# Edge pass: storing the per-tile running state to DRAM in sixteen-tile parts instead of whole chunks

A Trainium2 kernel in raw Bass, reviewed for correctness before it was run.

## The reference

~~~python
import numpy as np
import jax
import jax.numpy as jnp
def _softmax(x, axis=-1):
    return jax.nn.softmax(x, axis=axis)
def _gelu(x):
    return jax.nn.gelu(x, approximate=True)
def _silu(x):
    return jax.nn.silu(x)
def _sigmoid(x):
    return jax.nn.sigmoid(x)
def _layernorm(x, axis=-1, eps=1e-05):
    m = jnp.mean(x, axis=axis, keepdims=True)
    v = jnp.var(x, axis=axis, keepdims=True)
    return (x - m) / jnp.sqrt(v + eps)
def _scatter_add(tgt, idx, src, axis=0):
    return tgt.at[idx].add(src)
def _segment_sum(src, seg, n):
    return jax.ops.segment_sum(src, seg, n)
kernel_name = 'mk_gnn_preln_d1_gnn_r8_719f78'
def setup_inputs(seed: int=0):
    np.random.seed(seed)
    _w = jnp.asarray
    def _rec_inputs():
        import jax
        import jax.numpy as jnp
        _gk = jax.random.key(seed)
        x = -0.000202 + 1 * jax.random.normal(jax.random.fold_in(_gk, 1), (12500, 128), jnp.float32)
        _s = jax.random.randint(jax.random.fold_in(_gk, 2), (100000,), 0, 12500, jnp.int32)
        _d = jax.random.randint(jax.random.fold_in(_gk, 3), (100000,), 0, 12500, jnp.int32)
        _loop = jnp.arange(12500, dtype=jnp.int32)
        src = jnp.concatenate([_s, _d, _loop])
        dst = jnp.concatenate([_d, _s, _loop])
        _o = jnp.argsort(dst, stable=True)
        src = src[_o]
        dst = dst[_o]
        edge_attr_128 = -8.513e-05 + 0.999844 * jax.random.normal(jax.random.fold_in(_gk, 12), (212500, 128), jnp.float32)
        edge_weight1 = jax.random.uniform(jax.random.fold_in(_gk, 13), (212500, 1), jnp.float32, 0.0, 0.999998)
        return (x, src, dst, edge_attr_128, edge_weight1)
    x, src, dst, edge_attr_128, edge_weight1 = _rec_inputs()
    def _L0_gnn_setup():
        import jax, jax.numpy as jnp
        import numpy as np
        import math
        NUM_HEADS = 8
        HEAD_DIM = 16
        SCALE = 1.0 / math.sqrt(HEAD_DIM)
        def _segment_softmax(logits, seg, num):
            m = jax.ops.segment_max(logits, seg, num_segments=num)
            m = jax.lax.stop_gradient(jnp.where(jnp.isfinite(m), m, 0.0))
            e = jnp.exp(logits - m[seg])
            den = jax.ops.segment_sum(e, seg, num_segments=num)
            den = jnp.where(den == 0, 1.0, den)
            return e / den[seg]
        key = jax.random.key(seed)
        ks = jax.random.split(key, 9)
        N, E, F = (6250, 80000, 128)
        node_h = jax.random.normal(ks[0], (N, F), jnp.float32)
        edge_h = jax.random.normal(ks[1], (E, F), jnp.float32)
        distance = jax.random.uniform(ks[2], (E, 1), jnp.float32, minval=0.1, maxval=1.0)
        src = jax.random.randint(ks[3], (E,), 0, N, jnp.int32)
        dst = jax.random.randint(ks[4], (E,), 0, N, jnp.int32)
        def lin(k):
            kw, kb = jax.random.split(k)
            W = jax.random.normal(kw, (F, F), jnp.float32) / math.sqrt(F)
            b = jax.random.normal(kb, (F,), jnp.float32) * 0.02
            return (W, b)
        Wq, bq = lin(ks[5])
        Wk, bk = lin(ks[6])
        Wv, bv = lin(ks[7])
        Wo, bo = lin(ks[8])
        lam = jnp.array(1.0, jnp.float32)
        return dict(node_h=node_h, edge_h=edge_h, distance=distance, Wq=Wq, bq=bq, Wk=Wk, bk=bk, Wv=Wv, bv=bv, Wo=Wo, bo=bo, lam=lam, src=src, dst=dst)
    _L0_gnn_all = _L0_gnn_setup()
    _L0_gnn_in = {k: v for k, v in _L0_gnn_all.items() if k in ('Wq', 'bq', 'Wk', 'bk', 'Wv', 'bv', 'Wo', 'bo', 'lam')}
    del _L0_gnn_all
    return {'x': x, 'src': src, 'dst': dst, 'edge_attr_128': edge_attr_128, 'edge_weight1': edge_weight1, 'L0_gnn_Wq': _L0_gnn_in['Wq'], 'L0_gnn_bq': _L0_gnn_in['bq'], 'L0_gnn_Wk': _L0_gnn_in['Wk'], 'L0_gnn_bk': _L0_gnn_in['bk'], 'L0_gnn_Wv': _L0_gnn_in['Wv'], 'L0_gnn_bv': _L0_gnn_in['bv'], 'L0_gnn_Wo': _L0_gnn_in['Wo'], 'L0_gnn_bo': _L0_gnn_in['bo'], 'L0_gnn_lam': _L0_gnn_in['lam']}
def reference(x, src, dst, edge_attr_128, edge_weight1, L0_gnn_Wq, L0_gnn_bq, L0_gnn_Wk, L0_gnn_bk, L0_gnn_Wv, L0_gnn_bv, L0_gnn_Wo, L0_gnn_bo, L0_gnn_lam):
    import jax
    import jax.numpy as jnp
    def _L0_gnn_ref(node_h, edge_h, distance, Wq, bq, Wk, bk, Wv, bv, Wo, bo, lam, src, dst):
        import jax, jax.numpy as jnp
        import numpy as np
        import math
        NUM_HEADS = 8
        HEAD_DIM = 16
        SCALE = 1.0 / math.sqrt(HEAD_DIM)
        def _segment_softmax(logits, seg, num):
            m = jax.ops.segment_max(logits, seg, num_segments=num)
            m = jax.lax.stop_gradient(jnp.where(jnp.isfinite(m), m, 0.0))
            e = jnp.exp(logits - m[seg])
            den = jax.ops.segment_sum(e, seg, num_segments=num)
            den = jnp.where(den == 0, 1.0, den)
            return e / den[seg]
        N = node_h.shape[0]
        q = (node_h @ Wq.T + bq).reshape(N, NUM_HEADS, HEAD_DIM)
        k = (edge_h @ Wk.T + bk).reshape(-1, NUM_HEADS, HEAD_DIM)
        v = (node_h @ Wv.T + bv).reshape(N, NUM_HEADS, HEAD_DIM)
        qs, qd = (q[src], q[dst])
        in_m = jnp.sum(qs * k, axis=-1)
        out_m = jnp.sum(qd * k, axis=-1)
        diag_m = jnp.sum(qs * qd, axis=-1)
        att = jnp.power(distance, lam)
        score = (_segment_softmax(in_m * SCALE, dst, N) + _segment_softmax(out_m * SCALE, dst, N) + _segment_softmax(diag_m * SCALE, dst, N)) * att
        h = jax.ops.segment_sum(score[..., None] * v[dst], dst, num_segments=N)
        h = h.reshape(N, NUM_HEADS * HEAD_DIM)
        out = h @ Wo.T + bo
        return jax.nn.leaky_relu(out, negative_slope=0.1)
    h = jnp.maximum(_layernorm(x, axis=-1), 0.0)
    x = x + _L0_gnn_ref(h, edge_attr_128, edge_weight1, L0_gnn_Wq, L0_gnn_bq, L0_gnn_Wk, L0_gnn_bk, L0_gnn_Wv, L0_gnn_bv, L0_gnn_Wo, L0_gnn_bo, L0_gnn_lam, src, dst)
    return x
_drawn_inputs = setup_inputs
def setup_inputs(seed=0):
    import zlib
    import numpy as np
    out = dict(_drawn_inputs(seed))
    spreads = {}
    factors = {'L0_gnn_bq': 40.855, 'L0_gnn_bk': 64.0, 'L0_gnn_bv': 3.508, 'L0_gnn_bo': 5.336}
    for name, (base, spread) in spreads.items():
        noise = np.random.default_rng([zlib.crc32(name.encode()), seed]).standard_normal(out[name].shape)
        drawn = base * np.exp(spread * noise) if base else spread * noise
        out[name] = jnp.asarray(drawn.astype(out[name].dtype))
    for name, factor in factors.items():
        out[name] = (out[name] * factor).astype(out[name].dtype)
    return out
~~~

## The kernel before

This version passed the check below.

Parts that the change does not touch are left out, as marked.

~~~python
from contextlib import ExitStack
import concourse.bass as bass
from concourse import mybir
ALU = mybir.AluOpType
ACT = mybir.ActivationFunctionType
AX_X = mybir.AxisListType.X
F32 = mybir.dt.float32
I32 = mybir.dt.int32
BF16 = mybir.dt.bfloat16
P = 128
N, E, F = 12500, 212500, 128
H, D = 8, 16
SCALE = 1.0 / D ** 0.5
EPS = 1e-5
SLOPE = 0.1
NT = -(-N // P)
NPAD = P * NT
HALF = NT // 14
NSTEP = NT // HALF
NCH = -(-E // (P * P))
T = NCH * P
EPAD = P * T
SUP = 16
NSUP = P // SUP
GRP = 4
NG = SUP // GRP
CH = 3 * H
CPS = CH // NSUP
W1 = P + 1
ROW = 3 * CH
BIG = 2.0 ** 100
NN = NT + 1
NCOL = NCH * NSUP
LB = 11
NB = NN // LB
TINY = 2.0 ** -63
assert NCOL >= NN and NB * LB == NN and NB % 2
def need(eng, sem, n):
    if not isinstance(n, int) or n > 0:
        eng.wait_ge(sem, n)
def gnn_kernel(nc, x, idx, dst_rows, dst_prev, dst_first, ea, dist, wqvT, bqv, wkT, bk, woT, bo, lam, ident_in,
               iota_in, square_in, out):
    q_tab = nc.dram_tensor("q_tab", (NPAD + P, F), F32, kind="Internal").ap()
    near_tab = nc.dram_tensor("near_tab", (3, EPAD), BF16, kind="Internal").ap()
    v_tab = nc.dram_tensor("v_tab", (NPAD, F), F32, kind="Internal").ap()
    state = nc.dram_tensor("state", (EPAD, ROW), F32, kind="Internal").ap()
# ... lines 47 to 49 left out
    out_v = out.rearrange("(p t) f -> p (t f)", p=P)
    state_v = state.rearrange("(p t) r -> p (t r)", p=P)
    with ExitStack() as ctx:
        def sb(name, shape, dt=F32):
            return ctx.enter_context(nc.sbuf_tensor(name, shape, dt))
        def sem(name):
            return ctx.enter_context(nc.semaphore(name))
# ... lines 57 to 61 left out
        first_f = sb("first_f", [P, T])
        nid = sb("nid", [P, NCOL + 1])
        nidh = sb("nidh", [P, NCOL])
        pen = sb("pen", [P, T], BF16)
        att = sb("att", [P, T])
# ... lines 67 to 71 left out
        node_pass(nc, locals())
        rows = sb("rows", [P, 2, P, ROW])
        edge_pass(nc, locals(), rows)
        finish_runs(nc, locals(), rows)
        out_pass(nc, locals())
def node_pass(nc, env):
# ... lines 78 to 82 left out
    NLOAD = 9
    with ExitStack() as ctx:
        def sb(name, shape, dt=F32):
            return ctx.enter_context(nc.sbuf_tensor(name, shape, dt))
        def psum(name, shape):
            return ctx.enter_context(nc.psum_tensor(name, shape, F32))
        def sem(name):
            return ctx.enter_context(nc.semaphore(name))
# ... lines 91 to 156 left out
        def _(sp):
# ... lines 158 to 169 left out
            def step_pair(w):
                for b in range(2):
                    k = 2 * w + b
                    need(sp, h_ready, k - 1)
                    sp.dma_start(xs[:, b, :, :], x_v[:, bass.ds(k * HALF * F, HALF * F)]).then_inc(x_in[b], 16)
            def store_pair(w):
                for b in range(2):
                    k = 2 * w + b
                    sp.wait_ge(qv_copied, k + 1)
                    sp.dma_start(q_v[:, bass.ds(k * HALF * F, HALF * F)], qs[:, b, :, :]).then_inc(q_out[b], 16)
                    sp.dma_start(v_v[:, bass.ds(k * HALF * F, HALF * F)], vs[:, b, :, :]).then_inc(q_out[b], 16)
            step_pair(0)
            with sp.Fori(1, NSTEP // 2) as w:
                step_pair(w)
                store_pair(w - 1)
# ... lines 185 to 201 left out
        def _(act):
# ... lines 203 to 212 left out
            act.wait_ge(made, 2)
            with act.Fori(0, NSTEP // 2) as w:
                for b in range(2):
                    node_step(2 * w + b, b)
# ... lines 217 to 221 left out
        def _(pe):
            def node_step(k, b):
                pe.wait_ge(h_ready, k + 1)
                need(pe, hT_copied, k)
                for j in range(HALF):
                    t = nc.tensor.transpose(hT_ps[:, j, :], hb[:, b, j, :], ident[:, :])
                t.then_inc(hT_ready, 1)
                pe.wait_ge(hT_copied, k + 1)
                need(pe, qv_copied, k)
                for j in range(HALF):
                    m = nc.tensor.matmul(qv_ps[:, j, :], hT[:, b, j, :], wqv_sb[:, :], start=True, stop=True)
# ... lines 233 to 235 left out
            node_step(1, 1)
            with pe.Fori(1, NSTEP // 2) as w:
                for b in range(2):
                    node_step(2 * w + b, b)
        @block.vector
        def _(dve):
# ... lines 242 to 260 left out
            def take_qv(k, w, b):
                dve.wait_ge(qv_ready, k + 1)
                need(dve, q_out[b], 32 * w)
                for o, c0 in ((qs, 0), (vs, F)):
                    c = nc.vector.tensor_tensor(o[:, b, :, :], qv_ps[:, 0:HALF, c0:c0 + F],
# ... lines 266 to 275 left out
            dve.wait_ge(consts, 16 * NLOAD)
            nc.vector.tensor_scalar(nidh[:, :], nid[:, 0:NCOL], 0.5, None, ALU.add).then_inc(step, 1)
            dve.wait_ge(dst_in, 32)
            nc.vector.tensor_copy(dst_f[:, :], dst_i[:, 0, :]).then_inc(step, 1)
# ... lines 280 to 297 left out
            nc.vector.scalar_tensor_tensor(out=whole_pen[:, :], in0=nfirst[:, 2:3], scalar=BIG, in1=cont_pen[:, :],
                                           op0=ALU.mult, op1=ALU.add).then_inc(step, 1)
            nc.vector.tensor_tensor(nfirst[:, 3:4], nfirst[:, 0:1], nid[:, NCOL:NCOL + 1], ALU.add).then_inc(step, 1)
            dve.wait_ge(step, 14)
            nc.vector.tensor_copy(fix_i[:, :], nfirst[:, 3:4]).then_inc(step, 1)
            pair(0)
            with dve.Fori(1, NSTEP // 2) as w:
                pair(w)
            nc.vector.tensor_copy(bk_parts[:, 0, :], bk_f[:, :]).then_inc(step, 1)
# ... lines 307 to 315 left out
            nc.vector.tensor_tensor(rel[:, :].rearrange("p (c i) -> p c i", i=P),
                                    dst_f[:, :].rearrange("p (c i) -> p c i", i=P),
                                    dst_f[:, ::P].unsqueeze(2).to_broadcast([P, NCH, P]), ALU.subtract
                                    ).then_inc(step, 1)
            dve.wait_ge(step, 20)
# ... lines 321 to 335 left out
def edge_pass(nc, env, rows):
    ident, wk_sb, bk3_sb, ones3_sb, square_sb, first_f, nid, nidh = (env[k] for k in (
        "ident", "wk_sb", "bk3_sb", "ones3_sb", "square_sb", "first_f", "nid", "nidh"))
    pen, att, last_i, has = (env[k] for k in ("pen", "att", "last_i", "has"))
    q_tab, idx, ea, state_v, near_tab, dst_rows = (env[k] for k in (
        "q_tab", "idx", "ea", "state_v", "near_tab", "dst_rows"))
    dst_first = env["dst_first"]
    near_v = near_tab.rearrange("j (p t) -> j p t", p=P)
    with ExitStack() as ctx:
        def sb(name, shape, dt=F32):
            return ctx.enter_context(nc.sbuf_tensor(name, shape, dt))
        def psum(name, shape):
            return ctx.enter_context(nc.psum_tensor(name, shape, F32))
        def sem(name):
            return ctx.enter_context(nc.semaphore(name))
        ea_sb = sb("ea_sb", [P, 2, SUP * P])
        bases = sb("bases", [1, 2, P], I32)
        idx_sb = sb("idx_sb", [P, 2, SUP], I32)
        near_sb = sb("near_sb", [5, 2, SUP * P], BF16)
        window = sb("window", [P, NG, GRP, F])
        onehot = sb("onehot", [P, 2, GRP * P])
# ... lines 357 to 365 left out
        sign_out = sb("sign_out", [P, T], BF16)
        signs = sb("signs", [P, NCOL])
        tile_f = sb("tile_f", [P, NN])
        tile_i = sb("tile_i", [P, NN], I32)
# ... lines 370 to 398 left out
        sums_ready = sem("sums_ready")
        rows_ready = sem("rows_ready")
        rows_out = sem("rows_out")
        ones_ready = sem("ones_ready")
        pool_turns = sem("pool_turns1")
# ... lines 404 to 411 left out
        def over_chunks(eng, pair):
            for c in range(3):
                pair(c, 0)
                with eng.Fori(1, NSUP // 2) as h:
                    pair(c, h)
            with eng.Fori(3, NCH) as c:
                pair(c, 0)
                with eng.Fori(1, NSUP // 2) as h:
                    pair(c, h)
        def scanned(c, h, b):
            if isinstance(c, int) and isinstance(h, int) and (c - 1) * NSUP + 2 * h + b < 1:
                return None
            return None if isinstance(c, int) and c == 0 else (c - 1) * NSUP + 2 * h + b - 1
        @block.sync
        def _(sp):
            def load_bases(c):
                sp.dma_start(bases[0:1, bass.ds(c % 2, 1), :].rearrange("p a n -> p (a n)"),
                             dst_first[:, bass.ds(c * P, P)]).then_inc(bases_in, 16)
            def pair(c, h):
                if isinstance(h, int):
                    sp.wait_ge(bases_in, 16 * (c + 1))
                    if not isinstance(c, int) or c > 0:
                        load_bases(c + 1)
                for b in range(2):
                    u = c * NSUP + 2 * h + b
                    need(sp, prods_ready, NG * (u - 1))
                    sp.dma_start(idx_sb[:, b, :], idx[bass.ds(u, 1), :, :].rearrange("a p n -> (a p) n")
                                 ).then_inc(idx_in[b], 16)
                    sp.dma_start(near_sb[0:3, b, :].rearrange("j (r i) -> j r i", r=SUP),
                                 near_v[:, bass.ds((2 * h + b) * SUP, SUP), bass.ds(c * P, P)]
                                 ).then_inc(near_in[b], 16)
                    sp.dma_start(ea_sb[:, b, :], ea[bass.ds(u, 1), :, :].rearrange("a p n -> (a p) n")
                                 ).then_inc(ea_in[b], 16)
                    for g in range(NG):
                        _, base = nc.values_load_multi_w_load_instructions(
                            bases[0:1, bass.ds(c % 2, 1), bass.ds((2 * h + b) * SUP + g * GRP, GRP)].rearrange(
                                "p a n -> p (a n)"), engines=(mybir.EngineType.SP,),
                            min_val=0, max_val=N, skip_runtime_bounds_check_because="dst is a node's number")
                        need(sp, prods_ready, NG * (u - 1) + g + 1)
                        for j in range(GRP):
                            sp.dma_start(window[:, g, j, :], q_tab[bass.ds(base[j], P), :]
                                         ).then_inc(window_in[g], 16)
            sp.wait_ge(ones_ready, 1)
# ... lines 455 to 457 left out
            over_chunks(sp, pair)
            sp.wait_ge(bases_in, 16 * (NCH + 1))
        @block.gpsimd
        def _(pool):
            def pair(c, h):
                for b in range(2):
                    w = c * (NSUP // 2) + h
                    u = 2 * w + b
                    pool.wait_ge(idx_in[b], 16 * (w + 1))
                    for g in range(NG):
                        need(pool, prods_ready, NG * (u - 1) + g + 1)
                        pool.sem_inc(pool_turns, 1)
                        for j in range(GRP):
# ... lines 471 to 476 left out
            def batch(m, b):
                pool.wait_ge(batch_ready, m + 1)
                pool.sem_inc(pool_turns, 1)
                for j in range(LB):
                    pool.indirect_dma_start(out=rows_i[:, b, j * P:(j + 1) * P], out_offset=None, in_=dst_rows,
                                            in_offset=bass.IndirectOffsetOnAxis(ap=tile_b[:, b, j:j + 1], axis=0)
                                            ).then_inc(rows_in[b], 16)
            with pool.Fori(0, NB // 2) as m:
                batch(2 * m, 0)
                batch(2 * m + 1, 1)
            batch(NB - 1, 0)
        @block.tensor
        def _(pe):
            def squares(n, w, b, g):
                if g == 0:
                    pe.wait_ge(near_in[b], 16 * (w + 1))
                need(pe, onehot_ready, n - 1)
                nc.tensor.matmul(sq_ps[:, g % 2, :], square_sb[:, :], near_sb[:, b, g * GRP * P:(g + 1) * GRP * P],
                                 start=True, stop=True).then_inc(squares_ready, 1)
            def keys(n, w, b, g):
                if g == 0:
                    pe.wait_ge(ea_in[b], 16 * (w + 1))
                need(pe, prods_ready, n - 1)
                nc.tensor.matmul(k_ps[:, g % 2, :], ones3_sb[:, :], bk3_sb[:, :], start=True, stop=False,
                                 skip_group_check=True)
                for j in range(GRP):
                    t = g * GRP + j
                    m = nc.tensor.matmul(k_ps[:, g % 2, j * F:(j + 1) * F], ea_sb[:, b, t * P:(t + 1) * P],
                                         wk_sb[:, :], start=False, stop=True, skip_group_check=True)
                m.then_inc(k_ready, 1)
            def pick(n, u, g):
                pe.wait_ge(window_in[g], 16 * GRP * (u + 1))
                need(pe, qd_copied, n - 1)
                pe.wait_ge(onehot_ready, n + 1)
                for j in range(GRP):
                    m = nc.tensor.matmul(qd_ps[:, g % 2, j * F:(j + 1) * F], onehot[:, g % 2, j * P:(j + 1) * P],
                                         window[:, g, j, :], start=True, stop=True)
                m.then_inc(qd_ready, 1)
            def turn(v):
                pe.wait_ge(staged_ready, v + 1)
                for j in range(CPS):
                    t = nc.tensor.transpose(t_ps[:, j, :], staged[:, j, :], ident[:, :])
                t.then_inc(turned, 1)
            def pair(c, h):
                for b in range(2):
                    w = c * (NSUP // 2) + h
                    u = 2 * w + b
                    n = NG * u
                    squares(n, w, b, 0)
                    for g in range(NG):
                        if g + 1 < NG:
                            squares(n + g + 1, w, b, g + 1)
                        keys(n + g, w, b, g)
                        pick(n + g, u, g)
                        if g == 0 and scanned(c, h, b) is not None:
                            turn(scanned(c, h, b))
            over_chunks(pe, pair)
            with pe.Fori(NCOL - NSUP - 1, NCOL) as v:
                turn(v)
        @block.scalar
        def _(act):
            def pick_mask(n, g):
                act.wait_ge(squares_ready, n + 1)
                need(act, qd_ready, n - 1)
                nc.scalar.activation(onehot[:, g % 2, :], sq_ps[:, g % 2, :], ACT.Relu, bias=1.0, scale=-1.0
                                     ).then_inc(onehot_ready, 1)
            def take_qd(n, u, g):
                act.wait_ge(qd_ready, n + 1)
                need(act, prods_ready, n - NG + 1)
                nc.scalar.copy(qpair[:, g, 1, :], qd_ps[:, g % 2, :]).then_inc(qd_copied, 1)
            def count_tiles(u):
                need(act, signs_ready, u)
                nc.scalar.activation(sign_out[:, :], first_f[:, :], ACT.Sign, bias=nidh[:, bass.ds(u, 1)],
                                     scale=-1.0, accum_out=signs[:, bass.ds(u, 1)]).then_inc(signs_ready, 1)
            def stage(v):
                c, s = v // NSUP, v % NSUP
                act.wait_ge(logits_ready, NG * NSUP * (c + 1))
                nc.scalar.copy(staged[:, :, :],
                               logits[:, bass.ds(c % 2, 1), bass.ds(s * CPS, CPS), :].rearrange(
                                   "p a c i -> p (a c) i")).then_inc(staged_ready, 1)
                nc.scalar.copy(pen3[:, :, 1:W1],
                               pen[:, None, bass.ds(c * P, P)].to_broadcast([P, CPS, P]))
                act.wait_ge(rows_ready, v + 1)
                nc.scalar.copy(terms[:, 1:4, :, 0:1].rearrange("p k c o -> p k (c o)"),
                               rows[:, bass.ds((c + 1) % 2, 1), P - 1, :].rearrange("p a (k c) -> p (a k) c", k=3)[
                                   :, :, bass.ds(s * CPS, CPS)])
            def take_turned(v):
                act.wait_ge(turned, v + 1)
                nc.scalar.copy(terms[:, 1, :, 1:W1], t_ps[:, 0:CPS, :]).then_inc(terms_ready, 1)
            def exps(v):
                act.wait_ge(diffs_ready, v + 1)
                nc.scalar.activation(terms[:, 0:3:2, :, 1:W1], diffs[:, :, :, :], ACT.Exp, scale=SCALE
                                     ).then_inc(exps_ready, 1)
            def take_sums(v):
                c, s = v // NSUP, v % NSUP
                act.wait_ge(sums_ready, v + 1)
                nc.scalar.copy(
                    rows[:, bass.ds(c % 2, 1), :, :].rearrange("p a i (k c) -> p (a k) c i", k=3)[
                        :, :, bass.ds(s * CPS, CPS), :],
                    sums[:, :, :, 1:W1]).then_inc(rows_ready, 1)
            def pair(c, h):
                for b in range(2):
                    u = c * NSUP + 2 * h + b
                    v = scanned(c, h, b)
                    n = NG * u
                    pick_mask(n, 0)
                    pick_mask(n + 1, 1)
                    if v is not None:
                        stage(v)
                    take_qd(n, u, 0)
                    if v is not None:
                        take_turned(v)
                    pick_mask(n + 2, 2)
                    take_qd(n + 1, u, 1)
                    if v is not None:
                        exps(v)
                    pick_mask(n + 3, 3)
                    take_qd(n + 2, u, 2)
                    count_tiles(u)
                    take_qd(n + 3, u, 3)
                    if v is not None:
                        take_sums(v)
                        if isinstance(h, int) and b == 0:
                            store(c - 2)
            def store(c):
                act.wait_ge(rows_ready, NSUP * (c + 1) + 1)
                need(act, rows_out, 16 * c)
                act.dma_start(state_v[:, bass.ds(c * P * ROW, P * ROW)],
                              rows[:, bass.ds(c % 2, 1), :, :].rearrange("p a i r -> p (a i r)")
                              ).then_inc(rows_out, 16)
            def unit(v):
                stage(v)
                take_turned(v)
                exps(v)
                take_sums(v)
            act.wait_ge(ones_ready, 3)
            over_chunks(act, pair)
            unit(NCOL - NSUP - 1)
            store(NCH - 2)
            with act.Fori(NCOL - NSUP, NCOL) as v:
                unit(v)
            store(NCH - 1)
            act.wait_ge(rows_out, 16 * NCH)
        @block.vector
        def _(dve):
            nc.vector.memset(near_sb[:, :, :], 1.0).then_inc(ones_ready, 1)
            nc.vector.memset(rows[:, 1, P - 1, 0:CH], -BIG)
            nc.vector.memset(rows[:, 1, P - 1, CH:ROW], 0.0).then_inc(rows_ready, 1)
            nc.vector.memset(pen3[:, :, 0:1], -BIG).then_inc(ones_ready, 1)
            nc.vector.memset(terms[:, 0, :, 0:1], 0.0).then_inc(ones_ready, 1)
            def products(c, h, b, g):
                u = c * NSUP + 2 * h + b
                n = NG * u + g
                dve.wait_ge(q_in[g], 16 * GRP * (u + 1))
                need(dve, logits_ready, n - 1)
                dve.wait_ge(k_ready, n + 1)
                dve.wait_ge(qd_copied, n + 1)
                nc.vector.tensor_tensor(prod[:, g % 2, 0:2, :],
                                        k_ps[:, g % 2, :].unsqueeze(1).to_broadcast([P, 2, GRP * F]),
                                        qpair[:, g, :, :], ALU.mult)
                nc.vector.tensor_tensor(prod[:, g % 2, 2, :], qpair[:, g, 0, :], qpair[:, g, 1, :], ALU.mult
                                        ).then_inc(prods_ready, 1)
            def logits_of(c, h, b, g):
                dve.wait_ge(prods_ready, NG * (c * NSUP + 2 * h + b) + g + 1)
                if isinstance(h, int) and h + b + g == 0 and (not isinstance(c, int) or c > 1):
                    dve.wait_ge(staged_ready, NSUP * (c - 1))
                o = logits[:, bass.ds(c % 2, 1), :, bass.ds((2 * h + b) * SUP + g * GRP, GRP)].rearrange(
                    "p o (a c) r -> p (o a) r c", a=3)
                nc.vector.tensor_reduce(o, prod[:, g % 2, :, :].rearrange("p a (r c d) -> p a r c d", r=GRP, d=D),
                                        AX_X, ALU.add).then_inc(logits_ready, 1)
            def running_max(v):
                dve.wait_ge(rows_ready, v + 1)
                dve.wait_ge(terms_ready, v + 1)
                nc.vector.tensor_tensor_scan(sums[:, 0, :, :].rearrange("p c i -> p (c i)"),
                                             pen3[:, :, :].rearrange("p c i -> p (c i)"),
                                             terms[:, 1, :, :].rearrange("p c i -> p (c i)"), -BIG, ALU.add, ALU.max
                                             ).then_inc(max_ready, 1)
                dve.wait_ge(max_ready, v + 1)
                nc.vector.tensor_tensor(shifted[:, :, :], sums[:, 0, :, 0:P], pen3[:, :, 1:W1], ALU.add
                                        ).then_inc(shift_ready, 1)
                nc.vector.tensor_tensor(diffs[:, 1, :, :], terms[:, 1, :, 1:W1], sums[:, 0, :, 1:W1], ALU.subtract)
                dve.wait_ge(shift_ready, v + 1)
                nc.vector.tensor_tensor(diffs[:, 0, :, :], shifted[:, :, :], sums[:, 0, :, 1:W1], ALU.subtract
                                        ).then_inc(diffs_ready, 1)
            def running_sums(v):
                dve.wait_ge(exps_ready, v + 1)
                nc.vector.tensor_tensor(terms[:, 3, :, 1:W1], terms[:, 2, :, 1:W1],
                                        att[:, None, bass.ds(v // NSUP * P, P)].to_broadcast([P, CPS, P]), ALU.mult
                                        ).then_inc(weighted_ready, 1)
                dve.wait_ge(weighted_ready, v + 1)
                for k in (1, 2):
                    s = nc.vector.tensor_tensor_scan(sums[:, k, :, :].rearrange("p c i -> p (c i)"),
                                                     terms[:, 0, :, :].rearrange("p c i -> p (c i)"),
                                                     terms[:, k + 1, :, :].rearrange("p c i -> p (c i)"), 0.0,
                                                     ALU.mult, ALU.add)
                s.then_inc(sums_ready, 1)
            def pair(c, h):
                for b in range(2):
                    v = scanned(c, h, b)
                    for g in range(NG):
                        products(c, h, b, g)
                        if g > 0:
                            logits_of(c, h, b, g - 1)
                        elif b > 0:
                            logits_of(c, h, b - 1, NG - 1)
                        if v is not None and g == 0:
                            running_max(v)
                        if v is not None and g == 2:
                            running_sums(v)
                logits_of(c, h, 1, NG - 1)
            over_chunks(dve, pair)
            dve.wait_ge(signs_ready, NCOL)
            nc.vector.tensor_scalar(last_f[:, :], signs[:, 0:NN], 0.5, T // 2 - 1.0, ALU.mult, ALU.add
                                    ).then_inc(step, 1)
            dve.wait_ge(step, 1)
            nc.vector.tensor_scalar(tile_f[:, :], last_f[:, :], 0.0, None, ALU.max).then_inc(step, 1)
            dve.wait_ge(step, 2)
            nc.vector.tensor_copy(tile_i[:, :], tile_f[:, :]).then_inc(step, 1)
            dve.wait_ge(step, 3)
            def hand_over(m, b):
                nc.vector.tensor_copy(tile_b[:, b, :], tile_i[:, bass.ds(m * LB, LB)]).then_inc(batch_ready, 1)
            hand_over(0, 0)
            hand_over(1, 1)
            with dve.Fori(NCOL - NSUP - 1, NCOL) as v:
                running_max(v)
                running_sums(v)
            le = prod[:, 0, 0:3, :].rearrange("p a n -> p (a n)")[:, 0:LB * P].rearrange("p (l i) -> p l i", i=P)
            def count(m, b, done):
                dve.wait_ge(rows_in[b], done)
                need(dve, rows_used, m)
                nc.vector.tensor_tensor(le, rows_i[:, b, :].rearrange("p (l i) -> p l i", i=P),
                                        nid[:, bass.ds(m * LB, LB)].unsqueeze(2).to_broadcast([P, LB, P]), ALU.is_le
                                        ).then_inc(le_ready, 1)
                dve.wait_ge(le_ready, m + 1)
                nc.vector.tensor_reduce(cnt[:, bass.ds(m * LB, LB)], le, AX_X, ALU.add).then_inc(rows_used, 1)
            def two_counts(m):
                for b in range(2):
                    count(2 * m + b, b, 16 * LB * (m + 1))
                    hand_over(2 * m + b + 2, b)
            dve.wait_ge(logits_ready, NG * NCOL)
            two_counts(0)
            with dve.Fori(1, NB // 2 - 1) as m:
                two_counts(m)
            count(NB - 3, 0, 16 * LB * (NB // 2))
# ... lines 721 to 729 left out
def finish_runs(nc, env, rows):
    ident, fix_i, whole_pen, cont_pen, state = (env[k] for k in (
        "ident", "fix_i", "whole_pen", "cont_pen", "state"))
    with ExitStack() as ctx:
        def sb(name, shape, dt=F32):
            return ctx.enter_context(nc.sbuf_tensor(name, shape, dt))
        def psum(name, shape):
            return ctx.enter_context(nc.psum_tensor(name, shape, F32))
        def sem(name):
            return ctx.enter_context(nc.semaphore(name))
# ... lines 740 to 750 left out
        cfac = sb("cfac", [P, 2, CH])
        part = sb("part", [P, 2, 2, CH])
        fixed = sb("fixed", [P, 3, CH])
        ends_ps = psum("ends_ps", [P, 2, 4, P])
# ... lines 755 to 779 left out
        def _(pe):
            for k in range(3):
                nc.tensor.transpose(ends_ps[0:CH, 0, k, :], rows[:, (NCH - 1) % 2, P - 1, k * CH:(k + 1) * CH], ident[:, :])
            pe.wait_ge(pens_ready, 2)
            nc.tensor.transpose(ends_ps[0:CH, 1, 0, :], pens[:, 0, :], ident[:, :])
# ... lines 785 to 796 left out
        def _(dve):
# ... lines 798 to 836 left out
            for k in range(2):
                nc.vector.tensor_tensor(part[:, k, 0, :], carry[:, 1 + k, :], cfac[:, 0, :], ALU.mult)
                m = nc.vector.tensor_tensor(part[:, k, 1, :], fix[:, 1 + k, :], cfac[:, 1, :], ALU.mult)
            m.then_inc(dve_step, 1)
            dve.wait_ge(dve_step, 8)
            nc.vector.tensor_copy(fixed[:, 0, :], best[:, :])
            nc.vector.tensor_tensor(fixed[:, 1:3, :], part[:, :, 0, :], part[:, :, 1, :], ALU.add
                                    ).then_inc(fixed_ready, 1)
def out_pass(nc, env):
    ident, last_i, has, state, x_v, v_v, out_v = (env[k] for k in (
        "ident", "last_i", "has", "state", "x_v", "v_v", "out_v"))
    with ExitStack() as ctx:
        def sb(name, shape, dt=F32):
            return ctx.enter_context(nc.sbuf_tensor(name, shape, dt))
        def psum(name, shape):
            return ctx.enter_context(nc.psum_tensor(name, shape, F32))
        def sem(name):
            return ctx.enter_context(nc.semaphore(name))
# ... lines 855 to 887 left out
        def _(sp):
            def load(w):
                for b in range(2):
                    k = 2 * w + b
                    need(sp, res_ready, k - 1)
                    sp.dma_start(xs[:, b, :, :], x_v[:, bass.ds(k * HALF * F, HALF * F)]).then_inc(in_sem[b], 16)
                    sp.dma_start(vs[:, b, :, :], v_v[:, bass.ds(k * HALF * F, HALF * F)]).then_inc(in_sem[b], 16)
            sp.dma_start(wo_sb[:, :], env["woT"]).then_inc(wo_in, 16)
            sp.dma_start(bo_sb[:, :], env["bo"].to_broadcast([P, F])).then_inc(wo_in, 16)
            load(0)
            with sp.Fori(1, NSTEP // 2) as w:
                load(w)
        @block.gpsimd
        def _(pool):
            with pool.Fori(0, NSTEP // 2) as w:
                for b in range(2):
                    pool.wait_ge(batch_ready, 2 * w + b + 1)
# ... lines 905 to 911 left out
        def _(pe):
# ... lines 913 to 917 left out
            def project(k, b):
                pe.wait_ge(hvT_copied, k + 1)
                need(pe, z_step, k - 1)
                for j in range(HALF):
                    m = nc.tensor.matmul(z_ps[:, b, j, :], hvT[:, b, j, :], wo_sb[:, :], start=True, stop=True)
# ... lines 923 to 927 left out
            project(1, 1)
            with pe.Fori(1, NSTEP // 2) as w:
                for b in range(2):
                    turn(2 * w + b, b)
                    project(2 * w + b, b)
        @block.scalar
        def _(act):
            def copy(k, b):
                act.wait_ge(hvT_ready, k + 1)
                nc.scalar.copy(hvT[:, b, :, :], hT_ps[:, b, 0:HALF, :]).then_inc(hvT_copied, 1)
            def store(k, b):
                act.wait_ge(res_ready, k + 1)
                act.dma_start(out_v[:, bass.ds(k * HALF * F, HALF * F)], res[:, b, :, :]).then_inc(res_out[b], 16)
            copy(0, 0)
            copy(1, 1)
            store(0, 0)
            with act.Fori(1, NSTEP // 2) as w:
                copy(2 * w, 0)
                store(2 * w - 1, 1)
                copy(2 * w + 1, 1)
                store(2 * w, 0)
            store(NSTEP - 1, 1)
            for b in range(2):
                act.wait_ge(res_out[b], 16 * (NSTEP // 2))
        @block.vector
        def _(dve):
            def hand_over(k, b):
                nc.vector.tensor_copy(last_b[:, b, :], last_i[:, bass.ds(k * HALF + 1, HALF)]
                                      ).then_inc(batch_ready, 1)
            def scores(k, w, b):
# ... lines 958 to 966 left out
                nc.vector.tensor_tensor(score_m[:, :, :], score[:, :, :],
                                        has[:, bass.ds(k * HALF, HALF)].unsqueeze(2).to_broadcast([P, HALF, H]),
                                        ALU.mult).then_inc(step[3], 1)
                dve.wait_ge(step[3], k + 1)
# ... lines 971 to 976 left out
            def finish(k, w, b):
# ... lines 978 to 983 left out
                dve.wait_ge(y_step, k + 1)
                need(dve, res_out[b], 16 * w)
                nc.vector.tensor_tensor(res[:, b, :, :], y[:, :, :], xs[:, b, :, :], ALU.add).then_inc(res_ready, 1)
            dve.wait_ge(wo_in, 32)
# ... lines 988 to 993 left out
            finish(0, 0, 0)
            with dve.Fori(1, NSTEP // 2 - 1) as w:
                scores(2 * w, w, 0)
                hand_over(2 * w + 2, 0)
# ... lines 998 to 1006 left out
def kernel(**inputs):
    import ml_dtypes
    import numpy as np
    import concourse.bacc as bacc
    from concourse.bass_utils import run_bass_kernel_spmd
    def padded(a, rows, value):
        tail = np.full((rows - a.shape[0],) + a.shape[1:], value, a.dtype)
        return np.concatenate([a, tail])
    g = {k: np.asarray(v) for k, v in inputs.items()}
# ... lines 1016 to 1019 left out
    def by_tile(a):
        return a.reshape(NSUP, SUP, NCH, P).transpose(2, 0, 3, 1).reshape(NCH * NSUP, P, SUP)
    ea = padded(g["edge_attr_128"], EPAD, 0).reshape(NSUP, SUP, NCH, P, F).transpose(2, 0, 4, 1, 3)
    arrays = {
        "x": padded(g["x"], NPAD, 0),
        "idx": by_tile(src),
        "dst_rows": dst.reshape(P * NCH, P),
        "dst_prev": before.reshape(P, T),
        "dst_first": padded(dst[::P].reshape(P, NCH).T.reshape(NCH * P), (NCH + 2) * P, N).reshape(1, (NCH + 2) * P),
        "ea": ea.reshape(NCH * NSUP, F, SUP * P),
        "dist": padded(g["edge_weight1"], EPAD, 1).reshape(P, T),
        "wqvT": np.concatenate([g["L0_gnn_Wq"].T, g["L0_gnn_Wv"].T], axis=1),
# ... lines 1032 to 1037 left out
        "ident": np.eye(P, dtype=np.float32),
        "iota": np.concatenate([np.arange(P)[:, None] * NT + np.arange(-1, NCOL - 1)[None, :],
                                np.arange(P)[:, None] * T - 1], axis=1).astype(np.float32),
        "square": np.stack([one, one, -2 * one * at, at * at // 256 * 256, at * at % 256]).astype(ml_dtypes.bfloat16),
# ... lines 1042 to 1044 left out
    for name, a in arrays.items():
        a = np.ascontiguousarray(a)
        feeds[f"in_{name}"] = a
        args.append(nc.dram_tensor(f"in_{name}", a.shape, mybir.dt.from_np(a.dtype), kind="ExternalInput").ap())
    args.append(nc.dram_tensor("out_0", (NPAD, F), F32, kind="ExternalOutput").ap())
# ... lines 1050 to 1053 left out
~~~

## The change

The scalar engine used to write each finished chunk of `rows` to `state` in one large transfer as soon as its eighth unit was done. The change spreads that traffic: after each unit `v`, one sixteen-tile part of the previous chunk is stored, so eight smaller transfers ride along with the next chunk's eight units. Each store waits for the one before it. The last chunk has no later units to ride with and is still written whole at the end.

~~~diff
--- before.py
+++ after.py
@@ -595,29 +595,32 @@
                     count_tiles(u)
                     take_qd(n + 3, u, 3)
                     if v is not None:
                         take_sums(v)
-                        if isinstance(h, int) and b == 0:
-                            store(c - 2)
-            def store(c):
+                        if not isinstance(c, int) or c > 2 or (c == 2 and (not isinstance(h, int) or b > 0)):
+                            store(v - NSUP)
+            def store(m):
+                c, part = m // NSUP, m % NSUP
                 act.wait_ge(rows_ready, NSUP * (c + 1) + 1)
-                need(act, rows_out, 16 * c)
-                act.dma_start(state_v[:, bass.ds(c * P * ROW, P * ROW)],
-                              rows[:, bass.ds(c % 2, 1), :, :].rearrange("p a i r -> p (a i r)")
+                need(act, rows_out, 16 * m)
+                act.dma_start(state_v[:, bass.ds((c * P + part * SUP) * ROW, SUP * ROW)],
+                              rows[:, bass.ds(c % 2, 1), bass.ds(part * SUP, SUP), :].rearrange("p a i r -> p (a i r)")
                               ).then_inc(rows_out, 16)
             def unit(v):
                 stage(v)
                 take_turned(v)
                 exps(v)
                 take_sums(v)
             act.wait_ge(ones_ready, 3)
             over_chunks(act, pair)
-            unit(NCOL - NSUP - 1)
-            store(NCH - 2)
-            with act.Fori(NCOL - NSUP, NCOL) as v:
+            with act.Fori(NCOL - NSUP - 1, NCOL) as v:
                 unit(v)
-            store(NCH - 1)
-            act.wait_ge(rows_out, 16 * NCH)
+                store(v - NSUP)
+            act.wait_ge(rows_ready, NCOL + 1)
+            act.wait_ge(rows_out, 16 * (NCOL - NSUP))
+            act.dma_start(state_v[:, (NCH - 1) * P * ROW:NCH * P * ROW],
+                          rows[:, (NCH - 1) % 2, :, :].rearrange("p i r -> p (i r)")).then_inc(rows_out, 16)
+            act.wait_ge(rows_out, 16 * (NCOL - NSUP + 1))
         @block.vector
         def _(dve):
             nc.vector.memset(near_sb[:, :, :], 1.0).then_inc(ones_ready, 1)
             nc.vector.memset(rows[:, 1, P - 1, 0:CH], -BIG)
~~~

## The check

The check is the build for the chip, then a run in the instruction-level simulator with its race detector on. The run must end, and the outputs must be finite and agree with the reference within bounds. The ways it can end:

A. it passes
B. a data race: two accesses to the same memory (SBUF, PSUM or DRAM) that nothing orders, a PSUM bank conflict among them
C. a semaphore race: a wait that different increments can meet, or an increment or clear that is not ordered with a wait and can change what the wait sees
D. deadlock or hang: instructions wait on each other for ever, whether the build finds the cycle, the simulator stops, or the run times out
E. NaN or inf turns up in an output or on the way
F. wrong values: finite, but they differ from the reference by more than the check allows
G. a read of memory that was never written or still holds another tile's data, or an access out of bounds
H. the build refuses the kernel: no space, an operand or instruction that the hardware rules do not allow, or a check of the builder such as low-precision accumulation
I. the chip stops the program with an error

## The review, before the run

Constants: NCH = 13, NSUP = 8, SUP = 16, NCOL = 104, ROW = 72. `rows` is [P, 2, P, ROW], with the half chosen by the parity of the chunk.

**`rows`, store against the next writer.** ACT writes `rows` in `take_sums(v)`. It fills half `(v // 8) % 2`, three channels of each of the three quantities, over all 128 tile positions. In `edge_pass` the readers are the store DMA and `stage`.

In the old code, `store(c)` was issued after the last unit of chunk c. The next writer of that half is chunk c+2. Before it came `store(c+1)` with `need(act, rows_out, 16 * c)` evaluated at c+1, so the earlier store had landed by then.

In the new code, `store(v - NSUP)` follows `take_sums(v)`. Its wait `need(act, rows_out, 16 * m)` proves only that stores 0 to m-1 are done. The first crossing works out as follows:
- v = 15 (c = 3, h = 0, b = 0) issues `store(7)`: chunk 0, part 7, reading `rows[:, 0, 112:128, :]`. It waits for `rows_out >= 112`, which covers parts 0 to 6.
- v = 16 (b = 1) belongs to chunk 2, half 0. ACT runs `stage(16)`, `take_turned`, `exps` and `take_sums(16)`. Their waits are on `logits_ready`, `rows_ready`, `turned`, `diffs_ready` and `sums_ready`.
- `take_sums(16)` writes half 0, positions 0 to 127, channels 0 to 2 of each quantity. That includes positions 112 to 127.
- `rows_out >= 128`, which would show part 7 landed, is first waited for in `store(8)`, after that write.

So part 7's read and `take_sums(16)`'s write overlap in bytes with no semaphore between them. Program order on ACT covers only the issue of the DMA. The Trainium skill (DMA: Bandwidth & Descriptors) names the completion semaphore as the ordering an author has. No wait on `rows_out` stands between the two.

The pattern repeats at v = 24, 32 and so on up to 96. In the tail loop `store(87)` (chunk 10, half 0) is followed by `take_sums(96)` (chunk 12, half 0).

A part is 128 × 16 × 72 × 4 = 590 KB, a few microseconds, while a unit spans many instructions. The values would therefore probably come out right, but timing is not an order.

**Other parts.** Parts 0 to 6 of chunk c are known complete at `store(8c + 7)`, before the half is reused. While they fly, ACT writes the other half. `stage` only reads the stored half, so read meets read.

**Store source.** `act.wait_ge(rows_ready, NSUP * (c + 1) + 1)` includes the initial memset's increment, so all eight units of chunk c are in before any part is read. Safe.

**`rows_out` counts.** c = 2, h = 0, b = 0 gives v = 7 and is excluded; b = 1 gives `store(0)`. The paired loops end at v = 94 with `store(86)`. The tail v = 95 to 103 gives `store(87)` to `store(95)`. That makes 96 part stores, matching `16 * (NCOL - NSUP)`, and one more gives `16 * (NCOL - NSUP + 1)`. At most one store is in flight, so no wait can be met by the wrong increment. Safe.

**End.** `act.wait_ge(rows_ready, NCOL + 1)` is 105 = 1 + 104. The last chunk is stored whole and waited for before `finish_runs`. Safe.

**Layout and bounds.** `(c * P + part * SUP) * ROW` with 1152 elements matches the slice of `rows`. The largest start plus length stays inside T × ROW. The size-one `a` axis merged over a partial slice has a precedent in `bases[...].rearrange("p a n -> p (a n)")`. Register division and modulo of `v` were already used in `stage`.

**Deadlock.** Each store waits only on earlier stores and on units already computed. None seen.

**Numerics.** The same values go to the same addresses; no arithmetic changes.

The place that deserves the least trust is the handover from part 7 of chunk c to the first `take_sums` of chunk c+2.

Chances: A 11%, B 82%, C 2%, D 1%, E 0.5%, F 1%, G 0.5%, H 1.5%, I 0.5%.

Forecast: B

## The result

The version failed with a data race.

~~~text
RaceCondition: Single-core race (core 0)
WRITE(rows) without proper synchronization with prior op READ(rows) that updates rows_out to 128, but this WRITE only waited on rows_out >= 112. The prior op is SDMA packets on HWDGE queue of Activation (qActDynamicHW) engines 0,1,2,3,4,5,6,7,8,9,10,11,12,13,14,15 (#7 on engine 0).
Prior Instruction I-6364 : ACT DMACopy out=[dt.float32@state_set:R[Activation_tmp_6352][[119808, 128], [1, 1152]], R64[Activation_bcreg1_lo:Activation_bcreg1_hi]] in=[dt.float32@rows_set:R[Activation_tmp_6362][[18432, 128], [1, 1152]], R64[Activation_bcreg1_lo:Activation_bcreg1_hi]] queue=qActDynamicHW mode=Copy oob_is_err=True cce_op=AluOpType.bypass single_packet=False ant_dge_precooked=True  update:S[rows_out]+=16
Current Instruction I-6455 : ACT TensorCopy out=[dt.float32@rows_set:R[Activation_tmp_6460][[18432, 128], [24, 3], [1, 3], [72, 128]]] in=[dt.float32@sums_set+1:[[1161, 128], [129, 9], [1, 128]]]  update:S[rows_ready]++1
Prior Instruction Traceback:
  File
~~~

## The repair

A later version passed the same check. Against the failing version:

~~~diff
--- before.py
+++ after.py
@@ -589,32 +589,35 @@
                     pick_mask(n + 2, 2)
                     take_qd(n + 1, u, 1)
                     if v is not None:
                         exps(v)
                     pick_mask(n + 3, 3)
                     take_qd(n + 2, u, 2)
                     count_tiles(u)
                     take_qd(n + 3, u, 3)
                     if v is not None:
-                        take_sums(v)
                         if not isinstance(c, int) or c > 2 or (c == 2 and (not isinstance(h, int) or b > 0)):
+                            need(act, rows_out, 16 * (v - NSUP))
+                            take_sums(v)
                             store(v - NSUP)
+                        else:
+                            take_sums(v)
             def store(m):
                 c, part = m // NSUP, m % NSUP
                 act.wait_ge(rows_ready, NSUP * (c + 1) + 1)
-                need(act, rows_out, 16 * m)
                 act.dma_start(state_v[:, bass.ds((c * P + part * SUP) * ROW, SUP * ROW)],
                               rows[:, bass.ds(c % 2, 1), bass.ds(part * SUP, SUP), :].rearrange("p a i r -> p (a i r)")
                               ).then_inc(rows_out, 16)
             def unit(v):
                 stage(v)
                 take_turned(v)
                 exps(v)
+                act.wait_ge(rows_out, 16 * (v - NSUP))
                 take_sums(v)
             act.wait_ge(ones_ready, 3)
             over_chunks(act, pair)
             with act.Fori(NCOL - NSUP - 1, NCOL) as v:
                 unit(v)
                 store(v - NSUP)
             act.wait_ge(rows_ready, NCOL + 1)
             act.wait_ge(rows_out, 16 * (NCOL - NSUP))
             act.dma_start(state_v[:, (NCH - 1) * P * ROW:NCH * P * ROW],
~~~

## Which parts matter

Each of these was run through the same check:

- only the part of the repair at lines 598 to 601 (from `take_sums(v)`) of the failing version: failed with a data race, as before
- only the part of the repair at lines 604 to 604 (from `need(act, rows_out, 16 * m)`) of the failing version: failed with a data race, as before
- only the part of the repair at lines 612 to 612 (from `take_sums(v)`) of the failing version: failed with a data race, as before
- the repair without its part at lines 598 to 601 (from `take_sums(v)`) of the failing version: failed with a data race, as before
- the repair without its part at lines 604 to 604 (from `need(act, rows_out, 16 * m)`) of the failing version: passed the check
- the repair without its part at lines 612 to 612 (from `take_sums(v)`) of the failing version: failed with a data race, as before

## Why

**The fault.** The change kept the wait on `rows_out` inside `store`, and with stores split into parts that run after `take_sums` it no longer fully protects the next write of the same half of `rows`. The lines are:

- `need(act, rows_out, 16 * m)` inside `store(m)`, which proves that stores 0 to m-1 have landed but says nothing of store m.
- The call order `take_sums(v)`, then `store(v - NSUP)`, in `pair`, and the same order in the tail loop.

**The message counted out.** The first store is `store(0)` at v = 8. The store that brings `rows_out` to 128 is the eighth, `store(7)`, and its own wait is 16 × 7 = 112. Both numbers are in the message.

`store(7)` is issued at v = 15 (c = 3, h = 0, b = 0). It reads half 0, tile positions 112 to 127, all 72 columns, which gives the `[1, 1152]` run of the DMACopy.

The next unit is v = 16 (b = 1), of chunk 2, which uses half 0 again. `take_sums(16)` writes three columns of each of the three quantities at all 128 positions. That is the `[24, 3], [1, 3], [72, 128]` pattern of the TensorCopy, reading `sums` from element 1. It overlaps part 7 in nine columns at sixteen positions.

Between the two, ACT waits on no higher value of `rows_out`. The wait for 128 stands in `store(8)`, after the write. Program order on ACT covers only the issue of the DMA.

The version before was safe. `store(1)` came after the last unit of chunk 1 and waited for `rows_out >= 16`, so chunk 0 had left half 0 before chunk 2 wrote it.

**Where it recurs.** The same handover happens at each chunk boundary: v = 16, 24, up to 88 in `pair`, and v = 96 in the tail loop. There `store(87)` reads chunk 10 from half 0 and `take_sums(96)` writes chunk 12 into it.

**The repair.** It puts the wait for `16 * (v - NSUP)` in front of `take_sums(v)`. At v = 16 that is 128, so part 7 has landed before half 0 is written. At v = 96 it is 1408, which covers `store(87)`. The write now follows the completion of the read, so this is a cure and does not merely quiet the checker.

The runs sort the parts:

- The wait in `pair` (lines 598 to 601) is required. Without it the race stays, and the wait in `unit` alone is not enough.
- The wait in `unit` (line 612) is required. Without it the race stays, and the wait in `pair` alone is not enough. Since v = 96 runs in the tail loop, that crossing would account for this result.
- Deleting the wait inside `store` (line 604) cures nothing alone, and the repair passes with that wait kept. Since m = v - NSUP, it asks for the value just waited for, so it is redundant once the earlier wait exists.

The two failing runs that leave out one required part also lack the wait in `store`, so they are weaker than the failing version at that place. The runs of the `pair` part alone and of the `unit` part alone keep it and isolate each place better. The `else` branch in `pair` serves units with no store (v up to 7) and needs no wait.

**Not settled.** The message shows the first crossing only, and the messages of the partial runs are not printed. Whether the output values of the failing version were right, and what the moved wait costs in time, is not run. A wait placed only at the first unit of each chunk should also be enough by this count; not run.

## On a chip

The hazard is real on a chip: the Trainium skill (DMA: Bandwidth & Descriptors) says only the full completion increment shows that a transfer has landed, and nothing in the code holds ACT's write back until then. If the read of part 7 were still going on when `take_sums` wrote, `state` could silently receive values of the chunk two later for some channels. How often that would happen is not shown; a whole unit's instructions lie between issue and write, so it may be rare.

## The review in hindsight

The review named the fault and the right letter. The deciding step was to ask what `need(act, rows_out, 16 * m)` proves at the moment of the overwrite, not at the moment of the next store: "Its wait ... proves only that stores 0 to m-1 are done." It then walked v = 15 and v = 16 with numbers and reached `rows_out >= 112` against 128, the two values in the tool's message, and the same pair of operations, part 7's DMA and `take_sums(16)`.

It also counted on to the tail loop, `store(87)` against `take_sums(96)`. The runs bear this out, since repairing `pair` alone still failed.

It separated this from the counting question. The increments and waits on `rows_out` do add up and at most one store is in flight, but that closes the case for the semaphore and not for the buffer. It also did not let the likely timing of a 590 KB transfer stand in for an order.

## What to carry to other kernels

When one large store is split into parts that trail the computation, find every part that reads a buffer half and the first write that uses that half again. Check that waits for the completion of all those parts, the last one included, stand before the write. A wait inside the store that covers only earlier stores leaves the newest one open, and a DMA issued from an engine is not ordered against that engine's later writes by program order. Repeat the check in every copy of the loop, because fixing the main loop and not the tail left the race.
